# A change to a kernel

A Trainium2 kernel in raw Bass. Each change is traced through the code before it is run; then its result is given, and at the end why.

## The kernel

This version passes the check below. Parts that the changes do not touch are left out, as marked.

~~~python
from contextlib import ExitStack
import concourse.bass as bass
from concourse import mybir
F32 = mybir.dt.float32
F32R = mybir.dt.float32r
BF16 = mybir.dt.bfloat16
ALU = mybir.AluOpType
ACT = mybir.ActivationFunctionType
AX_X = mybir.AxisListType.X
P = 128
B, S, D = 8, 1024, 256
NT = S // P
KD = D // P
HALF = 512
NC = S // HALF
TC = HALF // P
DI, NS, DTR, NCONV = 512, 16, 64, 4
# ... lines 18 to 21 left out
H, DH, NG = 16, 16, 8
# ... lines 23 to 28 left out
FCH = 3
# ... lines 30 to 32 left out
FR = 7 * H
# ... lines 34 to 50 left out
def ring_plan(units, orders=None):
    plan, owner, turn = {}, {}, {"a": {}, "v": {}}
# ... lines 53 to 61 left out
    for n, (name, banks, drainers) in enumerate(units):
        need = {"a": 0, "v": 0}
        for bank in banks:
# ... lines 65 to 67 left out
        for bank in banks:
            owner[bank] = mine
        assert name not in plan
        plan[name] = (banks, n + 1, need, mine)
# ... lines 72 to 79 left out
MD = MI // ND
# ... lines 81 to 149 left out
        for unit in side_units(i):
# ... lines 151 to 167 left out
    tasks, before = {}, {}
    def add(engine, unit, length, tick, *after, late=None):
        kind = (engine, unit[0])
        tasks[(engine,) + unit] = (length, tick, [a for a in after + (before.get(kind),) if a],
                                    LATE[engine] if late is None else late)
        before[kind] = (engine,) + unit
# ... lines 174 to 248 left out
    for unit, start, _ in side_times():
        kind, j, last = unit[0], unit[1], unit[-1]
        after = {
            "xt": lambda: [("a", "norm", j, TC * unit[2] + TC - 1), ("p", "res", NC * (j - 1) + unit[2], TC - 1),
                           ("p", "xm", NC * (j - 1) + unit[2], MI - 1),
                           only(j == 1, ("p", "mh", MOE_PASSES - NC + unit[2], MF - 1))],
            "xm": lambda: [("a", "xt", j // NC, j % NC, KD - 1), ("p", "cv", j - 1, MI - 1), ("p", "m", j - 3, KD - 1)],
            "cv": lambda: [("a", "xm", j, last)],
# ... lines 257 to 315 left out
    for name, (length, tick, after, late) in tasks.items():
# ... lines 317 to 332 left out
def places(unit, width_of):
    out, at = [], 0
    for one in unit:
        out.append((one, at, width_of(*one)))
        at += width_of(*one)
    return out, at
def exps_plan():
    plan, at, out = {}, 0, []
    for g in range(PAIRS):
        for n, unit in enumerate(EXP_UNITS):
# ... lines 343 to 346 left out
            last = max(len(OUT_UNITS) * g + k + 1 for k, (tiles, ch) in enumerate(OUT_UNITS)
# ... lines 348 to 353 left out
def exps_of(g, jt, ch):
    for n, unit in enumerate(EXP_UNITS):
        for one, off, width in places(unit, exp_width)[0]:
            if one == (jt, ch):
                at, both, _ = EXPS_AT[g, n]
                return at, both // 2, off, width
def last_exp(g):
    return ("st", g, len(EXP_UNITS) - 1)
WIDE_BANKS = ([4, 5], [6, 7], [0, 1])
# ... lines 363 to 369 stand in the diff
           "wo": 0.61, "mt": 0.25, "ot": 0.96}
LEAD = 18
LAG = 3
SPANS = {"early": (-40, -27), "late": (-25, 5), "second": (-4, 31), "mlp": (21, 75), "close": (4, 30)}
def scores_length(unit, width_of):
    return sum(max(0.12, width_of(*one) / 2230) for one in unit)
# ... lines 376 to 378 left out
def layer1_tasks():
    tasks, before, place = {}, {}, {}
    def add(engine, unit, length, tick, *after, late=None):
        kind = (engine, unit[0])
        tasks[(engine,) + unit] = (length, tick, [a for a in after + (before.get(kind),) if a],
                                    LATE[engine] if late is None else late)
        before[kind] = (engine,) + unit
    def spread(units, first, span):
        total, at = sum(LENGTH[u[0]] for u in units), 0.0
        for u in units:
            place[u] = first + span[0] + (span[1] - span[0]) * at / total
            at += LENGTH[u[0]]
    def dense(unit, *after, a=(), v=()):
        kind = unit[0]
        add("p", unit, LENGTH[kind], place[unit], *after)
        if kind in EMPTY_A:
            add("a", unit, EMPTY_A[kind], place[unit], ("p",) + unit, *a)
        if kind in EMPTY_V:
            add("v", unit, EMPTY_V[kind], place[unit], (("a" if kind in ("xt", "qk", "pa", "pb") else "p"),) + unit, *v)
    def tiles(*kind):
        return [kind + (c, k) for c in range(NC) for k in range(KD)]
    def project(n):
        for u, (i, c) in enumerate([(i, c) for i in range(2) for c in range(NC)]):
            old = (n, u // 2 - 1, u % 2) if u > 1 else (n - 1, 1, u % 2)
            dense(("qk", n, i, c), ("v", "xt", n // 2, c, KD - 1), ("v", "weights_lo", 0), a=[("s", "save") + old] if n or u > 1 else [])
# ... lines 404 to 409 left out
        for n, unit in enumerate(MAX_UNITS):
# ... lines 411 to 419 left out
        for n, unit in enumerate(EXP_UNITS):
# ... lines 421 to 437 left out
    for b in range(B):
        first = b * ROW
        spread(tiles("xt", b) + [("qk", 2 * b, i, c) for i in range(2) for c in range(NC)], first, SPANS["early"])
        spread([u for c in range(NC) for u in
                [(kind, b, t) for t in range(TC * c, TC * (c + 1)) for kind in ("pa", "pb")] + [("lt", b, c), ("jw", b, c)]
                + [(kind, b, c, ch) for ch in range(FCH) for kind in ("fw", "fr")] + [("ms", b, c, i) for i in range(2)]],
               first, SPANS["late"])
        spread([("qk", 2 * b + 1, i, c) for i in range(2) for c in range(NC)], first, SPANS["second"])
        spread([(kind, b, r) for kind in ("e1", "e2") for r in range(4)]
               + [u for q in range(-1, NQ) for u in [("f1", b, q + 1, i) for i in range(MF // 2) if q + 1 < NQ]
# ... lines 448 to 450 left out
    for b in range(B):
        start = place["xt", b, 0, 0]
        add("s", ("fetch", b), 0.6, start - 20, ("p", "ms", b - 1, NC - 1, 1) if b else None, late=10.4)
# ... lines 454 to 462 left out
        for i in range(2):
            add("s", ("rows", b, i), 3.3, start - 8, ("v", "split", b), ("p", "e2", b - 1, 3) if b else None,
                late=3.0)
        for c, k in [u[2:] for u in tiles("xt", b)]:
            gone = [("p", "f1", b - 1, 2 * c + 1, MF // 2 - 1), ("p", "qk", 2 * b - 1, 1, c), ("p", "pb", b - 1, TC if c == 0 else NT - 1)]
            dense(("xt", b, c, k), ("v", "normal", b, 2 * c + 1), *(gone if b else ()))
        project(2 * b)
        project(2 * b + 1)
        for c in range(NC):
            for t in range(TC * c, TC * (c + 1)):
# ... lines 473 to 481 stand in the diff
            add("v", ("square", b, c), 1.86, at, ("v", "lines", b, TC * c + TC - 1),
                ("g", "feat_w", n // NC, n % NC) if n >= 0 else None)
            add("a", ("length", b, c), 2.9, at, ("v", "square", b, c))
            add("v", ("unit", b, c), 2.29, at, ("a", "length", b, c))
            dense(("lt", b, c), ("v", "unit", b, c))
            dense(("jw", b, c), ("a", "lt", b, c))
            free = ("p", "fr", b, c - 1, FCH - 1) if c else None
            add("g", ("feat_r", b, c), 4.15, at, ("v", "unit", b, c), free)
            add("g", ("feat_w", b, c), 4.14, at, ("a", "jw", b, c), free)
            for ch in range(FCH):
                dense(("fw", b, c, ch), ("g", "feat_w", b, c))
                dense(("fr", b, c, ch), ("g", "feat_r", b, c), ("p", "fw", b, c, ch),
                      v=[("v", "fw", b, c, ch), ("v", "split", b)] + ([("p", "ms", b, c - 1, 1)] if c else []))
            for ch in range(1, FCH):
                add("g", ("sum", b, c, ch), 1.22, place["fr", b, c, ch] + 1, ("v", "fr", b, c, ch))
            for i in range(2):
                dense(("ms", b, c, i), ("g", "sum", b, c, FCH - 1))
            add("a", ("logistic", b, c), 0.95, place["ms", b, c, 1], ("v", "ms", b, c, 1))
            add("v", ("gate", b, c), 2.1, place["ms", b, c, 1], ("a", "logistic", b, c), ("v", "pb", b, TC * c + TC - 1))
        for kind in ("e1", "e2"):
            for r in range(4):
                dense((kind, b, r), ("s", "rows", b, 1), ("p", "ms", b, NC - 1, 1), v=[("s", "up1" if kind == "e1" else "down1", b)])
        at = place["e1", b, 0]
        add("s", ("up1", b), 0.4, at - 12, ("p", "ms", b, NC - 1, 1), late=6.2)
        add("s", ("down1", b), 0.45, at - 12, ("p", "ms", b, NC - 1, 1), late=8.0)
# ... lines 507 to 509 left out
        add("s", ("resid", b), 0.45, at - 10, ("s", "store", b - 1, NT // 2 - 1) if b else None, late=5.4)
        add("v", ("bias", b), 2.2, at, ("s", "resid", b))
        for q in range(NQ):
            for i in range(MF // 2):
                dense(("f1", b, q, i), ("g", "below", b, i), ("p", "o", b, q - 2, TQ - 1) if q >= 2 else None)
            add("a", ("gelu", b, q), 4.5, place["f1", b, q, MF // 2 - 1] + 2, ("a", "f1", b, q, MF // 2 - 1))
            for t in range(TQ):
                dense(("o", b, q, t), ("a", "gelu", b, q), ("v", "e2", b, 3), v=[("v", "bias", b)])
        for c, k in [u[2:] for u in tiles("zt", b)]:
            dense(("zt", b, c, k), ("g", "join", NG * b + NG - 1))
        for i in range(NT // 2):
            dense(("wo", b, i), ("a", "zt", b, i // 2, KD - 1), v=[("v", "o", b, i, TQ - 1)])
            add("s", ("store", b, i), 0.5, place["wo", b, i], ("v", "wo", b, i), late=4.0)
    for g in range(PAIRS):
        pair(g)
    return tasks
# ... lines 526 to 532 stand in the diff
    if unit[1] in ("sm", "st"):
        wide = places(MAX_UNITS[unit[3]], max_width) if unit[1] == "sm" else places(EXP_UNITS[unit[3]], exp_width)
        return 1.1 * wide[1] / 2400 / length
    if unit[1] == "pv":
# ... lines 537 to 556 left out
def by_time(tasks, choices, pool_of, opens):
# ... lines 558 to 564 left out
    for name, (_, _, after, _) in tasks.items():
# ... lines 566 to 574 left out
    for _ in tasks:
# ... lines 576 to 602 left out
        length, _, _, late = tasks[name]
        end, e, unit = start + length, name[0], name[1:]
# ... lines 605 to 616 left out
        elif e in "av" and unit in banks:
# ... lines 618 to 623 left out
        for one in followers[name]:
# ... lines 625 to 632 left out
def all_tasks():
    tasks, late = layer0_tasks(), layer1_tasks()
    last, scanned = NH - 1, ("v", "gate", NH * ND - 1)
# ... lines 636 to 655 left out
    for name, (length, tick, after, wait) in late.items():
# ... lines 657 to 675 left out
    for unit in PE_ORDER:
        if unit in BANKS:
# ... lines 678 to 682 left out
def build(nc, x_in, w_in, p_in, moe1_in, moe2_in, resid, out):
    ctx = ExitStack()
    with ctx:
        def sb(name, shape, dt=F32, where=ctx):
            return where.enter_context(nc.sbuf_tensor(name, shape, dt))
        def sem(name):
            return ctx.enter_context(nc.semaphore(name))
# ... lines 690 to 694 left out
        def place(at, *buffers):
            views = []
            for name, shape, *dt in buffers:
                views.append(nc.alloc_sbuf_tensor_at(name, shape, dt[0] if dt else F32, offset=at))
                n = 4
                for extent in shape[1:]:
                    n *= extent
                at += -(-n // 32) * 32
            assert at <= arena_end, (at, arena_end)
            return views + [at]
# ... lines 705 to 707 left out
        ident = param("ident")
# ... lines 709 to 731 left out
        vals_cols = NT * H * VC1 + VP - VC1
        (qs, ks, exps, vals0, z0, parts, oT, rden, total, smax, smax2, gate_in, mem_in, gate8, l1_at) = place(
            arena_at, ("qs", [P, SLOTS, S], F32R), ("ks", [P, SLOTS, S], F32R), ("exps", [P, RING_COLS]),
            ("vals0", [P, vals_cols]), ("z0", [P, NT, D]), ("parts", [P, 2, 2, HALF], F32R), ("oT", [P, S]),
            ("rden", [P, NT, 2]), ("total", [P, NT, 2, VC1]), ("smax", [P, H, NT]), ("smax2", [P, 2, NT - TC, NC]),
            ("gate_in", [P, NT, H]), ("mem_in", [P, NT, H]), ("gate8", [P, NT]))
        l1_at = max(l1_at, early_at)
        OUT_AT = W_AT["out"][0]
        ln1_stats, ln1_mv, ln1_rstd, xn1, xT_hi, rows, later, w_hi, xT_lo, w_lo, body_at = place(
# ... lines 741 to 747 left out
            a, b = W_AT[name]
            return [part[:, a - L0_COLS:b - L0_COLS].rearrange("p (k n) -> p k n", k=k) for part in (w_hi, w_lo)]
        w_raw, _ = place(body_at - -(-4 * (OUT_AT - L0_COLS) // 32) * 32, ("w_raw", [P, OUT_AT - L0_COLS]))
# ... lines 751 to 758 stand in the diff
        g1_raw, _ = place(body_at + 4 * KD * FF, ("g1_raw", [P, KD, FF]))
        g1_hi, g1_lo, g2, h_at = place(body_at, ("g1_hi", [P, KD, FF], F32R), ("g1_lo", [P, KD, FF], F32R), ("g2", [P, MF, D]))
        h1, h1_end = place(h_at, ("h1", [P, 2, MF, QUARTER]))
# ... lines 762 to 764 left out
        xT, z, vals = (xT_hi, xT_lo), (z0, z1), (vals0, vals1)
        square, _ = place(lines_at, ("square", [P, TC, 2 * H, 6]))
# ... lines 767 to 841 left out
        setup1_v = sem("setup1_v")
# ... lines 843 to 851 left out
        drained_a = sem("drained_a")
        drained_v = sem("drained_v")
        xn_done = sem("xn_done")
        ln_var = sem("ln_var")
        ln_sqrt = sem("ln_sqrt")
        resid_in = sem("resid_in")
# ... lines 858 to 863 stand in the diff
        lines_done = sem("lines_done")
        feat_w_done = sem("feat_w_done")
        feat_r_done = sem("feat_r_done")
# ... lines 867 to 887 left out
        per_round = [chain_v, chain_a, chain_p, ring_filled, drained_a, drained_v]
        def claim(plan, unit):
            banks, _, need, _ = plan[unit]
            if need["a"]:
                nc.tensor.wait_ge(drained_a, need["a"])
# ... lines 893 to 895 left out
        def full(eng, plan, unit):
            banks, ready, _, _ = plan[unit]
            eng.wait_ge(ring_filled, ready)
            return ps[:, banks[0]:banks[-1] + 1, :].rearrange("p b n -> p (b n)")
        def drained(eng, plan, unit, who):
            eng.wait_ge(drained_a if who == "a" else drained_v, plan[unit][3][who])
# ... lines 902 to 907 left out
        def end_round(eng, leader=False):
            chain.update(v=0, a=0, p=0)
            eng.sem_inc(round_done, 1)
            if leader:
                eng.wait_ge(round_done, 5)
                for one in per_round + [round_done]:
                    eng.sem_clear(one)
# ... lines 915 to 932 left out
        def tokens(t, n=P, shift=1):
            return slice(shift + t * P, shift + t * P + n)
# ... lines 935 to 946 left out
        def _(sp):
# ... lines 948 to 966 left out
            def row_task(task):
# ... lines 968 to 987 left out
                elif kind == "again":
                    drained(sp, L0_PLAN, ("xt", min(b + 2, B - 1), NC - 1, KD - 1), "a")
# ... lines 990 to 998 left out
                elif kind == "fetch":
                    drained(sp, L0_PLAN, ("xt", b - 1, NC - 1, KD - 1), "a")
# ... lines 1001 to 1032 left out
            def attention_task(task):
# ... lines 1034 to 1070 left out
                elif kind == "save":
                    i, c = task[2:]
                    unit, half = parts[:, c, :, :], slice(c * HALF, (c + 1) * HALF)
                    for who in "av":
                        drained(sp, plan, ("qk", n, i, c), who)
                    for r, part in enumerate(((0, 0, 1), (0, 1, 0))[i]):
# ... lines 1077 to 1099 left out
                                     part.bitcast(F32)).then_inc(neg_in[n % SLOTS], 16)
                elif kind == "resid":
                    if n:
                        sp.wait_ge(out_left, 16 * (NT // 2) * n)
# ... lines 1104 to 1109 stand in the diff
                    sp.dma_start(out[n, 2 * i * P:(2 * i + 2) * P, :].rearrange("(t p) d -> p t d", p=P),
                                 x_row[:, 2 * i:2 * i + 2, :]).then_inc(out_left, 16)
            for task in SP_ORDER:
# ... lines 1113 to 1119 left out
        def _(pe):
            mm, tp = nc.tensor.matmul, nc.tensor.transpose
            def side(unit):
# ... lines 1123 to 1125 left out
                if kind == "xt":
                    c, k = unit[2], unit[3]
                    pe.wait_ge(norm_done, NT * j + TC * (c + 1))
                    for tt in range(TC):
                        last = tp(bank[:, tt * P:(tt + 1) * P], x_row0[:, TC * c + tt, k * P:(k + 1) * P], ident)
                elif kind == "xm":
                    m = unit[2]
                    drained(pe, L0_PLAN, ("xt", j // NC, j % NC, KD - 1), "a")
                    w = weight("in", KD)
                    for k in range(KD):
                        last = mm(bank, w[:, k, m * P:(m + 1) * P], xT0[:, k, half], start=(k == 0),
                                  stop=(k == KD - 1))
                elif kind == "cv":
# ... lines 1139 to 1141 left out
                    for k in range(NCONV):
                        last = mm(bank, taps[:, m, k, :], raw[:, m, k:k + HALF], start=(k == 0), stop=(k == NCONV - 1))
# ... lines 1144 to 1187 left out
                elif kind == "mh":
                    r, c = moe_part(j)
                    m = unit[2]
                    drained(pe, L0_PLAN, ("xt", 0, c, KD - 1), "a")
# ... lines 1192 to 1219 left out
            def add_y(j, e, u, d):
                slot = piece_of(j, e, u, d) % W_SLOTS
                for t in range(TC):
                    last = mm(acc_tile(t)[:, d * P:(d + 1) * P], heavy[:, slot, t * P:(t + 1) * P], ident,
                              is_transpose=True, start=(u == 0 and d == 0 and t % 2 == 0), stop=(u == NS),
                              skip_group_check=True)
# ... lines 1226 to 1251 left out
            def attend(e):
                kind, g = e[0], e[1]
                slot, use, b = g % SLOTS, g // SLOTS, g // NG
                if kind == "sm":
# ... lines 1256 to 1259 left out
                    for (it, ch), off, n in places(MAX_UNITS[e[2]], max_width)[0]:
                        for i in range(2):
                            head = slice(i * 64, i * 64 + 64)
                            last = mm(both[:, i * HALF + off:i * HALF + off + n], qs[head, slot, it * P:(it + 1) * P],
                                      ks[head, slot, ch * HALF:ch * HALF + n], start=True, stop=True,
                                      skip_group_check=True)
# ... lines 1266 to 1272 left out
                elif kind == "st":
# ... lines 1274 to 1276 left out
                    for (jt, ch), off, n in places(EXP_UNITS[e[2]], exp_width)[0]:
                        at = (ch + 1) * HALF - n
                        for i in range(2):
                            head = slice(i * 64, i * 64 + 64)
                            last = mm(both[:, i * HALF + off:i * HALF + off + n], ks[head, slot, jt * P:(jt + 1) * P],
                                      qs[head, slot, at:at + n], start=True, stop=True, skip_group_check=True)
                    last.then_inc(ring_filled, 1)
                elif kind == "pv":
# ... lines 1285 to 1293 left out
                    for place_of, jt in enumerate(crossing):
                        parity = place_of % 2
                        at, apart, off, n = exps_of(g, jt, ch)
                        for i in range(2):
                            tile = VP * (2 * parity + i)
                            first = (jt * H + 2 * (g % NG) + i) * VC1
                            last = mm(ps[tile:tile + VP, PV_BANK, HALF - n:], vals[b % 2][:, first:first + VP],
                                      exps[:, at + i * apart + off:at + i * apart + off + n], start=jt < 2,
                                      stop=jt >= TC * (ch + 1) - 2, skip_group_check=True)
                    last.then_inc(pt_read, 1)
                elif kind == "ot":
                    both = claim(plan, e)
                    pe.wait_ge(oT_done, NC * (g + 1))
                    for t in range(NT):
                        last = tp(both[:, t * P:(t + 1) * P], oT[:, t * P:(t + 1) * P], ident)
                    last.then_inc(ring_filled, 1)
            def dense(unit):
                kind, b = unit[0], unit[1]
                three = [(k, by, of) for k in range(KD) for by, of in ((0, 0), (0, 1), (1, 0))]
                if unit == ("xt", 0, 0, 0):
                    pe.wait_ge(y_gated, TC * NH * ND)
                elif unit == ("qk", 0, 0, 0):
# ... lines 1316 to 1323 stand in the diff
                    pe.wait_ge(xn_done, NT * b + TC * (c + 1))
                    for tt in range(TC):
                        last = tp(bank[:, tt * P:(tt + 1) * P], xn1[:, TC * c + tt, k * P:(k + 1) * P], ident)
                elif kind == "qk":
                    group, i, c = unit[1:]
                    b, g, w = group // 2, group % 2, weight_parts("qk")
                    drained(pe, plan, ("xt", b, c, KD - 1), "v")
                    for n, (k, by, of) in enumerate(three):
                        last = mm(bank, w[by][:, k, i * D + g * P:i * D + (g + 1) * P], xT[of][:, k, tokens(TC * c, HALF)],
                                  start=(n == 0), stop=(n == len(three) - 1))
                elif kind == "pa":
                    t, w = unit[2], weight_parts("ta")
                    drained(pe, plan, ("xt", b, t // TC, KD - 1), "v")
                    for n, (k, by, of) in enumerate(three):
                        last = mm(bank[:, 0:464], xT[of][:, k, tokens(t)], w[by][:, k, :], start=(n == 0),
                                  stop=(n == len(three) - 1))
# ... lines 1340 to 1350 stand in the diff
                    for tt in range(TC):
                        last = tp(bank[0:6 * H, tt * P:(tt + 1) * P],
                                  lines[:, c, tt, 0:H, :].rearrange("p h j -> p (h j)"), ident)
                elif kind == "jw":
                    drained(pe, plan, ("lt", b, unit[2]), "a")
                    for tt in range(TC):
                        last = mm(bank[:, tt * 96:(tt + 1) * 96], linesT[:, tt * P:(tt + 1) * P],
                                  param("jdiag")[0:96, :], start=True, stop=True)
                elif kind in ("fw", "fr"):
                    c, ch = unit[2:]
                    pe.wait_ge(feat_w_done if kind == "fw" else feat_r_done, NC * b + c + 1)
                    feat = feat_w if kind == "fw" else feat_r
                    for tt in range(TC):
                        last = tp(bank[0:FR, tt * P:(tt + 1) * P], feat[:, tt, ch * FR:(ch + 1) * FR], ident)
                elif kind == "ms":
                    c, i = unit[2:]
                    pe.wait_ge(prod_summed, (FCH - 1) * (NC * b + c + 1))
                    for j in range(2):
                        tt = 2 * i + j
                        last = mm(bank[:, j * H:(j + 1) * H], prod[:, 0, tt * P:(tt + 1) * P], param("sumpq")[0:FR, 0:H],
                                  start=True, stop=True)
                elif kind == "zt":
                    c, k = unit[2:]
                    pe.wait_ge(z_done, NG * (b + 1))
                    for tt in range(TC):
                        last = tp(bank[:, tt * P:(tt + 1) * P], z[b % 2][:, TC * c + tt, k * P:(k + 1) * P], ident)
# ... lines 1377 to 1396 left out
                elif kind == "f1":
                    q, i = unit[2:]
                    pe.wait_ge(g1_below, 4 * b + i + 1)
                    for j in range(2):
                        m = 2 * i + j
                        for n, (k, by, of) in enumerate(three):
                            last = mm(bank[:, j * QUARTER:(j + 1) * QUARTER], (g1_hi, g1_lo)[by][:, k, m * P:(m + 1) * P],
                                      xT[of][:, k, tokens(TQ * q, QUARTER)], start=(n == 0), stop=(n == len(three) - 1),
                                      skip_group_check=True)
# ... lines 1406 to 1422 left out
        def _(act):
            def f(out_, in_, func, **kw):
                return nc.scalar.activation(out_, in_, func, **kw)
# ... lines 1426 to 1432 left out
            f(neg_a[:, :], neg_a[:, :], ACT.Copy, scale=-1.0).then_inc(setup_a, 1)
# ... lines 1434 to 1438 left out
            def drain(unit):
                kind, j = unit[0], unit[1]
                bank = full(act, L0_PLAN, unit)
                if kind == "xt":
                    c, k = unit[2], unit[3]
                    f(xT0[:, k, c * HALF:(c + 1) * HALF], bank, ACT.Copy).then_inc(drained_a, 1)
                elif kind == "xm":
                    m = unit[2]
                    if m == 0 and j % NC == 0:
                        f(raw[:, :, 0:NCONV - 1], ident[:, 0:MI * (NCONV - 1)].rearrange("p (m k) -> p m k", m=MI),
                          ACT.Copy, scale=0.0).then_inc(pad_done, 1)
                    elif m == 0:
                        act.wait_ge(tail_done, j // NC + 1)
                        f(raw[:, :, 0:NCONV - 1], tail[:, :, :], ACT.Copy).then_inc(pad_done, 1)
                    f(raw[:, m, NCONV - 1:], bank, ACT.Copy).then_inc(drained_a, 1)
                    if m == MI - 1 and j % NC == 0:
# ... lines 1455 to 1457 left out
                        f(tail[:, :, :], raw[:, :, HALF:], ACT.Copy).then_inc(tail_done, 1)
                elif kind == "cv":
# ... lines 1460 to 1463 left out
                    f(xm[j % 2][:, m, :], bank, ACT.Identity, bias=param("convb")[:, m:m + 1]).then_inc(drained_a, 1)
                elif kind == "res":
                    f(gate[j % 2][:, unit[2], :], bank, ACT.Copy).then_inc(drained_a, 1)
                elif kind == "xd":
                    if j:
                        act.wait_ge(bc_saved, 16 * j)
                    f(xd_rows[:, :], bank[0:DTR + 2 * NS, :], ACT.Copy).then_inc(drained_a, 1)
                elif kind == "dl":
# ... lines 1472 to 1475 left out
                    f(delta[j % 2][:, m, :], bank, ACT.Identity, bias=param("dtb")[:, m:m + 1]).then_inc(drained_a, 1)
                elif kind == "yt":
                    act.wait_ge(tail_done, min((j + 2) // NC + 1, B))
                    f(yT[:, unit[2], :], bank, ACT.Copy).then_inc(drained_a, 1)
                elif kind == "m":
                    f(mT[:, unit[2], :], bank, ACT.Copy).then_inc(drained_a, 1)
                elif kind == "h":
                    m = unit[2]
                    f(h0[:, m, :], bank, ACT.Identity, bias=param("fb1")[:, m:m + 1]).then_inc(drained_a, 1)
                elif kind == "mh":
                    f(h0[:, unit[2], :], bank, ACT.Copy).then_inc(drained_a, 1)
            def task_of(task):
# ... lines 1488 to 1515 left out
                elif kind == "root":
# ... lines 1517 to 1519 left out
                    f(ln_minus[:, part], ln_mv[:, part, 0], ACT.Copy, scale=-1.0).then_inc(minus_done, 1)
# ... lines 1521 to 1547 left out
            def decay(k):
                j, e, n, d = k // STEPS, k // (NS * MD) % ND, k // MD % NS, k % MD
                act.wait_ge(softplus_done, deltas_done(j, e))
                if k >= banks:
# ... lines 1552 to 1556 left out
                    if old // STEPS % NC == 0 and not by_pool(old // MD % NS):
                        f(carry[:, old // (NS * MD) % ND, old // MD % NS, old % MD:old % MD + 1],
                          state_bank(old)[:, HALF - 1:HALF], ACT.Copy).then_inc(carried, 1)
                        act.wait_ge(carried, old // (NC * STEPS) * weighs_to(STEPS) + weighs_to(old % STEPS) + 1)
                f(state_bank(k), delta[j % 2][:, e * MD + d, :], ACT.Exp,
                  scale=neg_a[:, (e * MD + d) * NS + n:(e * MD + d) * NS + n + 1]).then_inc(decay_done, 1)
            plan = L1_PLAN
            def attention_task(task):
                kind, n = task[0], task[-1] if len(task) == 1 else task[1]
                if kind == "later":
                    act.wait_ge(y_gated, TC * NH * ND)
                    f(later[:, HALF - P:], param("mask"), ACT.Copy).then_inc(setup1_a, 1)
                elif kind == "st":
# ... lines 1570 to 1573 left out
                    f(exps[:, at:at + width].rearrange("p (i n) -> p i n", i=2), both, ACT.Exp,
                      scale=float(DH) ** -0.5).then_inc(drained_a, 1)
                elif kind == "mt":
# ... lines 1577 to 1579 left out
                    f(neg_hi, bank[0:2 * NT, 0:P], ACT.Copy, scale=-1.0).then_inc(drained_a, 1)
                elif kind == "turn":
# ... lines 1582 to 1585 left out
                    f(oT[:, ch * HALF:(ch + 1) * HALF], ps[:, PV_BANK, :], ACT.Copy).then_inc(oT_done, 1)
# ... lines 1587 to 1590 left out
                elif kind == "split":
                    act.wait_ge(xn_done, NT * n + 1)
                    act.wait_ge(setup1_p, 1)
                    if n:
                        act.wait_ge(rows_in, 192 * n)
                    f(split_hi, xn1[0:2 * NT + 2, 0, :], ACT.Copy).then_inc(split_done, 1)
# ... lines 1597 to 1603 stand in the diff
                    own = part_of_weights(n)
                    f(w_hi[:, own], w_raw[:, own], ACT.Copy).then_inc(weights_hi, 1)
                elif kind == "above":
                    r = task[2]
                    at = slice(r * D, (r + 1) * D)
                    drained(act, plan, ("e1", n, r), "v")
                    f(g1_hi[:, :, at], g1_raw[:, :, at], ACT.Copy).then_inc(g1_above, 1)
                elif kind == "qk":
# ... lines 1612 to 1616 left out
                    f(parts[:, c, 0, :], bank, ACT.Identity, bias=param("qkb")[:, col:col + 1]).then_inc(drained_a, 1)
                elif kind == "pa":
                    t = task[2]
# ... lines 1620 to 1629 stand in the diff
                elif kind == "lt":
                    f(linesT[:, :], full(act, plan, task)[0:6 * H, :], ACT.Copy).then_inc(drained_a, 1)
                elif kind == "jw":
                    f(jlines[:, :, :, :].rearrange("p t h j -> p (t h j)"), full(act, plan, task)[:, 0:TC * 6 * H],
                      ACT.Copy).then_inc(drained_a, 1)
                elif kind == "logistic":
                    c = task[2]
                    drained(act, plan, ("ms", n, c, 1), "v")
                    own = slice(TC * c, TC * (c + 1))
                    f(mem_in[:, own, :], mem_in[:, own, :], ACT.Exp, scale=-1.0).then_inc(ones_added, 1)
                    f(gate_in[:, own, :], gate_in[:, own, :], ACT.Exp, scale=-1.0).then_inc(ones_added, 1)
                    act.wait_ge(ones_added, 2 * (NC * n + c) + 1)
                    f(mem_in[:, own, :], mem_in[:, own, :], ACT.Identity, bias=heads, scale=heads).then_inc(sig_done, 1)
                    act.wait_ge(ones_added, 2 * (NC * n + c) + 2)
                    f(gate_in[:, own, :], gate_in[:, own, :], ACT.Copy, bias=1.0).then_inc(sig_done, 1)
                elif kind == "zt":
# ... lines 1646 to 1648 left out
                    f(zT[:, k, c * HALF:(c + 1) * HALF], full(act, plan, task), ACT.Copy).then_inc(drained_a, 1)
                elif kind == "f1":
# ... lines 1651 to 1655 left out
                    last.then_inc(drained_a, 1)
                elif kind == "gelu":
                    q = task[2]
                    drained(act, plan, ("f1", n, q, MF // 2 - 1), "a")
# ... lines 1660 to 1669 left out
        def _(dve):
# ... lines 1671 to 1765 left out
            V.tensor_scalar(param("sumpq")[0:FR, 0:H], param("sumpq")[0:FR, 0:H], 1.0, None, ALU.min).then_inc(setup_v, 1)
# ... lines 1767 to 1797 left out
            scale, rate, rates = param("scale"), param("decay")[0:FR, :], param("ew")[0:FR, 0:FCH]
# ... lines 1799 to 1835 left out
            def attention_task(task):
                kind, b = task[0], task[-1] if len(task) == 1 else task[1]
                if kind in ("sm", "mt", "ot"):
                    attend(task)
                elif kind == "zeros":
# ... lines 1841 to 1848 stand in the diff
                    for t in (2 * task[2], 2 * task[2] + 1):
                        V.bn_stats(ln1_stats[:, t, :], xn1[:, t, :]).then_inc(stats_seen, 1)
                elif kind == "spread":
                    dve.wait_ge(stats_seen, NT * (b + 1))
# ... lines 1853 to 1871 left out
                elif kind == "xt":
                    c, k = task[2:]
                    bank, at = full(dve, plan, task), tokens(TC * c, HALF)
                    drained(dve, plan, task, "a")
                    V.tensor_tensor(xT_lo[:, k, at], bank, xT_hi[:, k, at].bitcast(F32), ALU.subtract).then_inc(drained_v, 1)
                elif kind == "qk":
# ... lines 1878 to 1883 left out
                elif kind == "pa":
# ... lines 1885 to 1890 left out
                    V.tensor_tensor(into[:, :, 0:DH], bank[:, 0:D].rearrange(by_head, h=H),
                                    param("vb").rearrange(by_head, h=H), ALU.add).then_inc(vals_done, 1)
# ... lines 1893 to 1897 left out
                elif kind == "lines":
                    t = task[2]
                    dve.wait_ge(outer_done, NT * b + t + 1)
# ... lines 1901 to 1922 left out
                elif kind == "fw":
                    c, ch = task[2:]
                    bank = full(dve, plan, task)
                    if c == 0:
                        V.memset(gsum[:, ch, 0:1], 0.0).then_inc(gsum_set, 1)
                    else:
                        V.tensor_copy(gsum[:, ch, 0:1], gsum[:, ch, HALF:HALF + 1]).then_inc(gsum_set, 1)
                    dve.wait_ge(gsum_set, (b * NC + c) * FCH + ch + 1)
                    V.tensor_tensor_scan(gsum[:, ch, 1:], rate.broadcast_to([FR, HALF]), bank[0:FR, :],
                                         gsum[:, ch, 0:1], ALU.mult, ALU.add).then_inc(drained_v, 1)
                elif kind == "fr":
                    c, ch = task[2:]
                    bank = full(dve, plan, task)
                    drained(dve, plan, ("fw", b, c, ch), "v")
                    if c:
                        full(dve, plan, ("ms", b, c - 1, 1))
                    V.scalar_tensor_tensor(prod[:, ch, :], gsum[:, ch, 0:HALF], rates[:, ch:ch + 1], bank[0:FR, :], ALU.mult,
                                           ALU.mult)\
                        .then_inc(drained_v, 1)
                elif kind == "ms":
                    first = TC * task[2] + 2 * task[3]
                    V.tensor_tensor(mem_in[:, first:first + 2, :],
                                    full(dve, plan, task)[:, 0:2 * H].rearrange("p (t h) -> p t h", t=2),
# ... lines 1946 to 1956 left out
                elif kind == "e1":
# ... lines 1958 to 1960 left out
                    V.scalar_tensor_tensor(own, full(dve, plan, task).rearrange("p (k n) -> p k n", k=KD), scale, own,
                                           ALU.mult, ALU.add).then_inc(drained_v, 1)
                elif kind == "e2":
                    at = slice(task[2] * D // 4, (task[2] + 1) * D // 4)
                    outer_part = full(dve, plan, task).rearrange("p (e n q) -> p q e n", e=2, q=MF // 2)
                    dve.wait_ge(mlp1_down_in, 16 * (b + 1))
                    own = g2[:, :, at].rearrange("p (q e) n -> p q e n", e=2)
# ... lines 1968 to 1974 stand in the diff
                    bank = full(dve, plan, task)
                    dve.wait_ge(biased, b + 1)
                    V.tensor_tensor(x_row[:, t, :], bank[:, 0:D], x_row[:, t, :], ALU.add).then_inc(drained_v, 1)
# ... lines 1978 to 1996 left out
        def _(pool):
# ... lines 1998 to 2024 left out
            G.memset(const[:, 1:2], float(H)).then_inc(consts_set, 1)
# ... lines 2026 to 2041 left out
            def attention_task(task):
                kind, n = task[0], task[1]
                if kind == "clear":
# ... lines 2045 to 2053 left out
                    else:
                        if n == 5:
                            pool.wait_ge(x_kept, 16 * B)
                        one = vals[n - 4]
                        G.memset(one[:, NT * H * VC1:], 0.0)
                        ins = G.memset(one[:, 0:NT * H * VC1].rearrange("p (n d) -> p n d", d=VC1)[:, :, DH], 1.0)
# ... lines 2060 to 2080 left out
                    pool.wait_ge(joined1, n + 1)
                    part = z[b % 2][:, :, g * 2 * DH:(g + 1) * 2 * DH].rearrange("p t (h d) -> p t h d", h=2)
                    G.tensor_tensor(part, part, total[:, :, :, 0:DH], ALU.add)\
                        .then_inc(z_done, 1)
# ... lines 2085 to 2090 stand in the diff
                    right = pt2[:, t % TC, :].rearrange("p (l i) -> p l i", i=4)
                    G.tensor_tensor(outer[:, t % 2], left.unsqueeze(3).broadcast_to([P, 2 * H, 4, 4]),
                                    right.unsqueeze(2).broadcast_to([P, 2 * H, 4, 4]), ALU.mult).then_inc(outer_done, 1)
                elif kind == "sum":
                    c, ch = task[2:]
                    drained(pool, plan, ("fr", n, c, ch), "v")
# ... lines 2097 to 2099 left out
                elif kind in ("feat_r", "feat_w"):
                    c = task[2]
                    if c:
                        full(pool, plan, ("fr", n, c - 1, FCH - 1))
                    if kind == "feat_r":
                        pool.wait_ge(lines_done, NC * n + c + 1)
                        products(G, feat_r, lines[:, c, :, H:2 * H, :]).then_inc(feat_r_done, 1)
                    else:
                        drained(pool, plan, ("jw", n, c), "a")
                        products(G, feat_w, jlines[:, :, :, :]).then_inc(feat_w_done, 1)
# ... lines 2110 to 2190 left out
~~~

## The check

Each version is built for the chip and then run in the instruction-level simulator with its race detector on. The run must end, and the outputs must be finite and agree with the reference within bounds. A version can fail by a data race, a semaphore race, a deadlock, NaN or inf, wrong values, a read of memory that it has not written, or a refusal by the build. The simulator fills memory that was never written with NaN and refuses most reads of bytes that still belong to an earlier tile.

## Change 1, to the kernel above

~~~diff
--- before.py
+++ after.py
@@ -363,7 +363,7 @@
 DENSE_BANKS = ([3], [0], [1], [4], [5], [6], [7])
 PARTNER = {0: 1, 1: 0, 4: 5, 5: 4, 6: 7, 7: 6}
 PV_BANK = 2
-LENGTH = {"xt": 0.44, "qk": 1.40, "pa": 1.28, "pb": 1.40, "lt": 0.44, "jw": 0.89, "fw": 0.44, "fr": 0.44, "ms": 0.44,
+LENGTH = {"xt": 0.44, "qk": 1.40, "pa": 1.28, "pb": 0.92, "lt": 0.44, "jw": 0.89, "fw": 0.44, "fr": 0.44, "ms": 0.44,
           "zt": 0.44, "wo": 1.72, "e1": 0.23, "e2": 0.23, "f1": 1.46, "o": 3.44}
 EMPTY_A = {"xt": 0.48, "qk": 0.59, "pa": 0.33, "pb": 0.13, "lt": 0.5, "jw": 0.44, "zt": 0.49, "f1": 0.73, "mt": 0.25}
 EMPTY_V = {"xt": 0.6, "qk": 0.66, "pa": 0.42, "pb": 0.34, "fw": 1.36, "fr": 0.67, "ms": 0.11, "e1": 0.66, "e2": 0.66, "o": 0.34,
@@ -473,9 +473,14 @@
                 n = NT * b + t
                 dense(("pa", b, t), ("v", "xt", b, t // TC, KD - 1), ("v", "weights_lo", 1), ("p", "o", b - 1, NQ - 1, TQ - 1) if b else None,
                       ("v", "gate", b - 1, NC - 1) if b else None, ("p", "zt", b - 2, NC - 1, KD - 1) if b > 1 else None,
-                      a=[("g", "outer", (n - TC) // NT, (n - TC) % NT)] if n >= TC else [])
-                dense(("pb", b, t), ("p", "pa", b, t))
-                add("g", ("outer", b, t), 1.05, place["pb", b, t], ("a", "pb", b, t),
+                      a=([("g", "outer", (n - TC) // NT, (n - TC) % NT)] if n >= TC else []) + ([("s", "shift", b - 1, NC - 1)] if b and t == 0 else []))
+                dense(("pb", b, t), ("p", "pa", b, t), a=[("s", "shift", b - 1, NC - 1)] if b else [])
+                if t % TC == TC - 1:
+                    add("s", ("shift", b, c), 0.8, place["pb", b, t], ("a", "pb", b, t),
+                        ("g", "outer", (n - TC) // NT, (n - TC) % NT) if n >= TC else None, late=2.2)
+            for t in range(TC * c, TC * (c + 1)):
+                n = NT * b + t
+                add("g", ("outer", b, t), 1.05, place["pb", b, t], ("s", "shift", b, c),
                     ("v", "lines", (n - 2) // NT, (n - 2) % NT) if n >= 2 else None)
                 add("v", ("lines", b, t), 0.6, place["pb", b, t], ("g", "outer", b, t))
             at, n = place["lt", b, c], NC * b + c - 1
@@ -526,7 +531,7 @@
 WINDOW, LOW = 3.413, 0.44
 ACTIVE0 = {"add": 1.2, "held": 1.2, "xt": 1.2, "yt": 1.2, "dl": 0.5, "mu": 0.0, "var": 0.0}
 ACTIVE = {"xt": 1.2, "zt": 1.2, "lt": 1.1, "fw": 1.1, "fr": 1.1, "ot": 1.2, "mt": 1.2, "jw": 0.72, "ms": 0.24, "e1": 0.03, "e2": 0.03,
-          "pb": 0.62, "f1": 0.92}
+          "f1": 0.92}
 def active_of(unit, length):
     if unit[0] != "L1":
         return ACTIVE0.get(unit[0], 1.0)
@@ -751,8 +756,8 @@
         split_hi, split_lo = rows[0:2 * NT + 2, 0, :], rows[96:98 + 2 * NT, 0, :]
         neg_hi, neg_lo = rows[32:32 + 2 * NT, 0, 0:P], rows[32:32 + 2 * NT, 0, P:]
         zero_rows = rows[80:82, 0, :]
-        pt1, pt2, outer, lines, norm, feat_w, feat_r, gsum, lines_at = place(
-            body_at, ("pt1", [P, TC, 2 * 4 * H]), ("pt2", [P, TC, 2 * 4 * H]), ("outer", [P, 2, 2 * H, 4, 4]),
+        pt1, pt2, ahead, outer, lines, norm, feat_w, feat_r, gsum, lines_at = place(
+            body_at, ("pt1", [P, TC, 2 * 4 * H]), ("pt2", [P, TC, 2 * 4 * H]), ("ahead", [P, NT + 1, 64]), ("outer", [P, 2, 2 * H, 4, 4]),
             ("lines", [P, 2, TC, 2 * H, 6]), ("norm", [P, TC * 2 * H]), ("feat_w", [P, TC, NPQ * H]),
             ("feat_r", [P, TC, NPQ * H]), ("gsum", [FR, FCH, 1 + HALF]))
         linesT, jlines, late_at = place(lines_at, ("linesT", [6 * H, HALF]), ("jlines", [P, TC, H, 6]))
@@ -858,6 +863,8 @@
         split_done = sem("split_done")
         rows_in = sem("rows_in")
         outer_done = sem("outer_done")
+        ahead_set = sem("ahead_set")
+        shifted = sem("shifted")
         lines_read = sem("lines_read")
         lines_sq = sem("lines_sq")
         lines_sqrt = sem("lines_sqrt")
@@ -1104,6 +1111,14 @@
                     else:
                         sp.wait_ge(x_kept, 16 * B)
                     sp.dma_start(x_row[:, :, :], resid[n + 1].rearrange("(t p) d -> p t d", p=P)).then_inc(resid_in, 16)
+                elif kind == "shift":
+                    c = task[2]
+                    drained(sp, plan, ("pb", n, TC * c + TC - 1), "a")
+                    sp.wait_ge(ahead_set, n + 1)
+                    if NC * n + c:
+                        sp.wait_ge(outer_done, TC * (NC * n + c))
+                    sp.dma_start(pt1[1:P, :, 0:64], ahead[0:P - 1, TC * c + 1:TC * (c + 1) + 1, :]).then_inc(shifted, 16)
+                    sp.dma_start(pt1[0:1, :, 0:64], ahead[P - 1:P, TC * c:TC * (c + 1), :]).then_inc(shifted, 16)
                 elif kind == "store":
                     i = task[2]
                     drained(sp, plan, ("wo", n, i), "v")
@@ -1316,8 +1331,6 @@
                     pe.wait_ge(weights_lo, 1)
                 elif unit == ("pa", 0, 0):
                     pe.wait_ge(weights_lo, 2)
-                elif unit == ("pb", 0, 0):
-                    pe.wait_ge(setup1_v, 2)
                 bank = claim(plan, unit)
                 if kind == "xt":
                     c, k = unit[2:]
@@ -1340,11 +1353,8 @@
                 elif kind == "pb":
                     t, w = unit[2], weight_parts("tb")
                     for n, (k, by, of) in enumerate(three):
-                        mm(bank[:, 0:D], xT[of][:, k, tokens(t)], w[by][:, k, 0:D], start=(n == 0),
-                           stop=(n == len(three) - 1), skip_group_check=True)
-                    for n, (k, by, of) in enumerate(three):
-                        last = mm(bank[:, D:D + 64], xT[of][:, k, tokens(t, shift=0)], w[by][:, k, D:D + 64],
-                                  start=(n == 0), stop=(n == len(three) - 1), skip_group_check=True)
+                        last = mm(bank[:, 0:D + 64], xT[of][:, k, tokens(t)], w[by][:, k, :], start=(n == 0),
+                                  stop=(n == len(three) - 1))
                 elif kind == "lt":
                     c = unit[2]
                     pe.wait_ge(lines_done, NC * b + c + 1)
@@ -1597,7 +1607,7 @@
                 elif kind == "xt":
                     c, k = task[2:]
                     if (n, c, k) == (0, 0, 0):
-                        act.wait_ge(setup1_v, 2)
+                        act.wait_ge(setup1_v, 1)
                     f(xT_hi[:, k, tokens(TC * c, HALF)], full(act, plan, task), ACT.Copy).then_inc(drained_a, 1)
                 elif kind == "weights_hi":
                     act.wait_ge(weights1_in, 16)
@@ -1620,10 +1630,17 @@
                     bank = full(act, plan, task)
                     if NT * n + t >= TC:
                         act.wait_ge(outer_done, NT * n + t - TC + 1)
+                    if t == 0:
+                        if n:
+                            act.wait_ge(shifted, 32 * NC * n)
+                        f(ahead[:, 0, :], ident[:, 0:64], ACT.Copy, scale=0.0).then_inc(ahead_set, 1)
                     f(pt1[:, t % TC, 64:128], bank[:, D:D + 64], ACT.Copy)
                     f(pt2[:, t % TC, :], bank[:, D + 64:D + 192], ACT.Copy).then_inc(drained_a, 1)
                 elif kind == "pb":
-                    f(pt1[:, task[2] % TC, 0:64], full(act, plan, task)[:, D:D + 64], ACT.Copy).then_inc(drained_a, 1)
+                    bank = full(act, plan, task)
+                    if n:
+                        act.wait_ge(shifted, 32 * NC * n)
+                    f(ahead[:, task[2] + 1, :], bank[:, D:D + 64], ACT.Copy).then_inc(drained_a, 1)
                 elif kind == "length":
                     act.wait_ge(lines_sq, NC * n + task[2] + 1)
                     f(norm[:, :], norm[:, :], ACT.Sqrt).then_inc(lines_sqrt, 1)
@@ -1841,8 +1858,6 @@
                     drained(dve, L0_PLAN, ("yt", NH - 2, MI - 1), "a")
                     drained(dve, L0_PLAN, ("res", NH - 1, TC - 1), "a")
                     drained(dve, L0_PLAN, ("dl", NH - 1, MI - 1), "a")
-                    for one in xT:
-                        V.memset(one[:, :, 0:1].bitcast(F32), 0.0).then_inc(setup1_v, 1)
                     V.tensor_tensor(param("outb"), param("outb"), param("gb2"), ALU.add).then_inc(setup1_v, 1)
                 elif kind == "stats":
                     dve.wait_ge(x_loaded, 16 * (b + 1))
@@ -1968,7 +1983,7 @@
                     V.scalar_tensor_tensor(own, outer_part, scale, own, ALU.mult, ALU.add).then_inc(drained_v, 1)
                 elif kind == "bias":
                     dve.wait_ge(resid_in, 16 * (b + 1))
-                    dve.wait_ge(setup1_v, 3)
+                    dve.wait_ge(setup1_v, 1)
                     V.tensor_tensor(x_row[:, :, :], x_row[:, :, :], wide(param("outb"), NT), ALU.add).then_inc(biased, 1)
                 elif kind == "o":
                     t = TQ * task[2] + task[3]
@@ -2085,6 +2100,7 @@
                 elif kind == "outer":
                     t = task[2]
                     drained(pool, plan, ("pb", n, t), "a")
+                    pool.wait_ge(shifted, 32 * (NC * n + t // TC + 1))
                     if NT * n + t >= 2:
                         pool.wait_ge(lines_read, NT * n + t - 1)
                     left = pt1[:, t % TC, :].rearrange("p (l i) -> p l i", i=4)
~~~

### Trace

1. Hunks in order.
 - `LENGTH["pb"]` drops to 0.92 (scheduler only).
 - In `layer1_tasks`, an SP task `shift` is added per (b, c). `outer` depends on it, and `pa` at t=0 and `pb` depend on the previous batch's last shift.
 - `ACTIVE` loses `pb`.
 - A buffer `ahead [P, 9, 64]` goes between `pt2` and `outer`, moving later buffers up.
 - Semaphores `ahead_set` and `shifted` are added.
 - SP issues two DMAs from `ahead` to `pt1[..., 0:64]`.
 - PE drops a `setup1_v` wait, and `pb` becomes one group of 320 columns.
 - ACT waits `setup1_v` 1, clears `ahead[:, 0, :]`, and drains `pb` into `ahead`.
 - DVE drops two memsets of xT column 0, and `bias` waits for 1.
 - Pool's `outer` waits on `shifted`.

2. Does the data land on the right token? The old second group read `tokens(t, shift=0)`, so row p of tile t held the projection of token 128t+p-1, with column 0 zeroed. Now tile t goes to `ahead[:, t+1, :]`. For c=0 the first DMA puts `ahead[0:127, 1:5]` in `pt1[1:128, 0:4]`: row p gets row p-1 of the same tile. The second puts `ahead[127, 0:4]` in `pt1[0, 0:4]`: row 0 of tile t gets the last token of tile t-1. Tile 0 gets `ahead[127, 0]`, cleared by a Copy with scale 0.0 from `ident`, which is finite. For c=1 the slices are 5:9 and 4:8; slot 4 is tile 3, and 8 is the last of nine slots. The values match a zero-padded shift.

3. Is every source byte written first? SP runs `drained(sp, plan, ("pb", n, TC * c + TC - 1), "a")` and `sp.wait_ge(ahead_set, n + 1)`. ACT completes in FIFO order, so the last pb count covers the earlier drains. For c=1, slot 4 was drained before tile 7. The two DMAs cover all 128 destination rows, all four tiles, columns 0:64; ACT's `pa` writes 64:128. `outer` therefore reads no unwritten columns.

4. Semaphore values. Each shift adds 16+16=32. Pool waits for `32 * (NC*n + t//TC + 1)`: 32 for (0,0), 64 for (0,1), 224 for (3,0), 512 for (7,1). Can shift (n, c+1) help meet the earlier wait? Its issue waits `outer_done >= TC * (NC*n + c)` in its own indices: 4 for (0,1), 28 for (3,1), 60 for (7,1). Those outers have already waited for the preceding shift's full 32. Only one pair is in flight, and every wait is for a whole pair. The Trainium skill says on the DMA page that only the full count means landed data; 127 partitions use one engine, but the sequencer supplies the remaining increments, so 16 per DMA still holds.

5. Overwriting `pt1`. The same `outer_done` wait covers all readers of the previous half. Can ACT's write to columns 64:128 overlap the strided DMA? The first pa of half 1, t=4, waits `outer_done >= 1`; outer 0 already needed `shifted >= 32`. The next shift follows the pb drains of its own half. These accesses are separated in time, so the closeness of the column ranges does not matter.

6. Overwriting `ahead`. Within a batch, half 0 reads slots 0 to 4 while ACT may write 5 to 8: disjoint. Across batches, pa at t=0 and each pb wait `shifted >= 64*n`, all shifts of earlier batches. n=1 needs 64, n=7 needs 448; both are reached before this batch's shifts. Closed by `act.wait_ge(shifted, 32 * NC * n)`.

7. Deadlock? SP's shift(b, c) needs the pb drains and prior-half outers; Pool needs shift(b, c); ACT of batch b needs only shift(b-1, 1). The task graph carries these edges: `a=[("s", "shift", b - 1, NC - 1)]`, `("a", "pb", b, t)` for the last t, and the prior outer. The added loop keeps `outer` and `lines` in t order, so their per-kind chains are intact. `ahead_set` has no explicit edge, but it comes from pa(b,0), which precedes the relevant pb work on PE and waits on nothing from the same batch's shifts. No cycle appears. The elided order builder is not checkable here.

8. The changed pb matmul. It writes 320 fp32 columns, 1280 bytes, inside one 2048-byte bank. One group runs over six terms with start only at n=0. The moving slice `w[by][:, k, :]` must be 320 wide; its definition is left out, while the removed lines used exactly 0:D and D:D+64. No mismatch is shown. DVE's pb drain depends on ACT's drain as before.

9. `setup1_v`. Increments go from three to one. The printed waits drop from 2 to 1 for xt, from 3 to 1 for bias, and the pb wait vanishes. The xt wait still follows ACT's drains of layer-0 work, because the remaining add comes after DVE's `drained` lines, which wait for them. Is column 0 of xT read anywhere? qk, pa, pb and f1 use `tokens` with shift 1, so column 0 is never touched in printed code.

10. Aliasing. `ahead` is 9*64*4=2304 bytes. Relative to `body_at`, it occupies 4096-6400, `outer` moves to 6400-10496, `lines` to 10496-16640, `norm` to 17152. If FF is 1024, `g1_raw` is at 8192-16384 and now overlaps the end of `outer`, and `lines` and `norm` reach into `g2`. Can up1 or down1 land too early? Both have the task dependency `("p", "ms", b, NC - 1, 1)`. The ms matmul waits `prod_summed`, which follows fr, feat_r, unit, the lines reads and therefore outer and shifted. Everything in the moved region is consumed by then, except `gsum`, whose reads also precede ms through the fr drain.

11. The reverse direction: ACT writes `ahead` over `g1_hi` in batch b+1. `bank = full(act, plan, task)` precedes it. PE's pa depends on the last `o` of batch b; the Trainium skill says on the TensorE page that matmuls complete in program order, so the weight reads are over. `outer` and `lines` over g1_lo and g2 come later still. The clear in pa follows the same wait.

12. Space and DMA form. `late_at` moves up by 2304 bytes; the lines that use `late_at` and define `arena_end` are left out, so no total can be formed. The DMAs are fp32 to fp32, SBUF to SBUF, partitions in dim 0, with 127*4=508 runs of 256 bytes: far below 65,535. Removing `pb` from `ACTIVE` leaves it like `pa` and `qk`, which have no entry either.

13. Weighing: no printed line yields a fault. The riskiest new access is the DMA write to `pt1` across partitions, closed by `pool.wait_ge(shifted, ...)` on the reader and `sp.wait_ge(outer_done, ...)` on the writer. Leftover risk is the arena total and the reordered schedule exposing an alias in elided lines. The forecast is a pass.

Verdict before the run: it passes the check (chance of passing: 80 in 100).

### Result

The version passed the check.

## Why change 1 passed

A near version read memory that it had not written, or went out of bounds:

~~~text
RuntimeError: Attempt to read data for sbuf tensor ahead_112 (id: 72) accessed memory that's potentially conflicting with
  - g1_hi_122 (line 703, 
~~~

From that version to this one:

~~~diff
--- before.py
+++ after.py
@@ -474,5 +474,5 @@
                 dense(("pa", b, t), ("v", "xt", b, t // TC, KD - 1), ("v", "weights_lo", 1), ("p", "o", b - 1, NQ - 1, TQ - 1) if b else None,
                       ("v", "gate", b - 1, NC - 1) if b else None, ("p", "zt", b - 2, NC - 1, KD - 1) if b > 1 else None,
-                      a=[("g", "outer", (n - TC) // NT, (n - TC) % NT)] if n >= TC else [])
+                      a=([("g", "outer", (n - TC) // NT, (n - TC) % NT)] if n >= TC else []) + ([("s", "shift", b - 1, NC - 1)] if b and t == 0 else []))
                 dense(("pb", b, t), ("p", "pa", b, t), a=[("s", "shift", b - 1, NC - 1)] if b else [])
                 if t % TC == TC - 1:
@@ -1115,5 +1115,5 @@
                     c = task[2]
                     drained(sp, plan, ("pb", n, TC * c + TC - 1), "a")
-                    sp.wait_ge(ahead_set, 1)
+                    sp.wait_ge(ahead_set, n + 1)
                     if NC * n + c:
                         sp.wait_ge(outer_done, TC * (NC * n + c))
@@ -1631,5 +1631,7 @@
                     if NT * n + t >= TC:
                         act.wait_ge(outer_done, NT * n + t - TC + 1)
-                    elif NT * n + t == 0:
+                    if t == 0:
+                        if n:
+                            act.wait_ge(shifted, 32 * NC * n)
                         f(ahead[:, 0, :], ident[:, 0:64], ACT.Copy, scale=0.0).then_inc(ahead_set, 1)
                     f(pt1[:, t % TC, 64:128], bank[:, D:D + 64], ACT.Copy)
~~~

The weakest place is slot 0 of `ahead`, the zero for the token before each sequence. The arena is reused: `ahead` and `g1_hi` are placed by two calls that both start at `body_at`, and `ahead` takes bytes 4096 to 6400 counted from there. In each batch, "above" writes `g1_hi` before the MLP. A zero written in batch 0 is therefore gone by batch 1, though slots 1 to 8 are rewritten by every batch's pb drains.

The passing version clears again each batch. `if t == 0:` runs the Copy with scale 0.0, after `act.wait_ge(shifted, 32 * NC * n)` has finished the older reads. SP then waits `sp.wait_ge(ahead_set, n + 1)`.

The near version cleared only under `elif NT * n + t == 0:` and waited for 1. Its message names a read of `ahead_112` conflicting with `g1_hi_122`. It does not name the instruction; likely it is batch 1's first shift from `ahead[P - 1:P, TC * c:TC * (c + 1), :]`, with c = 0, the only shift slice holding slot 0.

The deciding rule, from the message and the check: the simulator refuses most reads, under the old name, of bytes since written under another tensor's name.

On a chip. No chip run of this version is shown, and a pass in the simulator leaves that open.

The trace in hindsight. One sentence of step 7 is false: ACT of batch b does not need only shift(b-1, 1). Its pa drains from t=4 on wait for `outer_done` of the same batch, and those outers wait for shift(b, 0), as step 5 itself says for batch 0. The conclusion stands, because shift(b, 0) needs only the first half's pb drains, the clear and earlier outers, so no cycle forms. Step 3 decided it together with step 11: the first ties each shift to `ahead_set >= n + 1`, the second places the clear after batch b's last MLP reads. Step 10 recounts right: 9*64*4 = 2304 bytes, so `ahead` ends at 6400. The trace saw the overlap with `g1_hi` but never said outright that slot 0 loses its zero each batch, and it ranked the `pt1` DMA as riskiest instead. Step 10 assumed FF is 1024; step 8's weight width, step 7's order builder and step 12's arena total rest on left-out lines. The pass settles the order builder for the simulator only; the arena total is settled at the build, by the assert in `place`.

To carry over. When a constant is put in a buffer whose arena bytes another phase reuses, check that it is rewritten in every round and that the reader's wait counts rounds, not just the first write.
